# A change to a kernel

A Trainium2 kernel in raw Bass. Each change is traced through the code before it is run; then its result is given, and at the end why.

## The inputs

From the reference program:

~~~python
kernel_name = 'mk_macaron_d1_jaxref_r4_7e7b45'
_drawn_inputs = setup_inputs
def setup_inputs(seed: int=0):
    np.random.seed(seed)
    _w = jnp.asarray
    def _L0_attn_setup():
        import jax, jax.numpy as jnp
        import numpy as np
        DT = 0.01
        DAMP_MIN = 0.0005
        BATCH, SEQ, D_IN, N_STATE = (16, 512, 256, 128)
        key = jax.random.key(seed)
        k1, k2, k3, k4, k5 = jax.random.split(key, 5)
        u = jax.random.normal(k1, (BATCH, SEQ, D_IN), jnp.float32)
        A_real = jnp.minimum(jax.random.normal(k2, (N_STATE,), jnp.float32) * 0.1 - DAMP_MIN, -DAMP_MIN)
        A_imag = jax.random.normal(k3, (N_STATE,), jnp.float32)
        B = jax.random.normal(k4, (N_STATE, D_IN), jnp.float32) * 0.02
        C = jax.random.normal(k5, (D_IN, N_STATE), jnp.float32) * 0.02
        return {'u': u, 'A_real': A_real, 'A_imag': A_imag, 'B': B, 'C': C}
    _L0_attn_in = _L0_attn_setup()
    def _L0_ffn_setup():
        import jax, jax.numpy as jnp
        import numpy as np
        B, S, D, E, F = (2, 512, 256, 8, 1024)
        key = jax.random.key(seed)
        ks = jax.random.split(key, 4)
        return {'hidden_states': jax.random.normal(ks[0], (B, S, D), dtype=jnp.float32), 'Wr': jax.random.normal(ks[1], (D, E), dtype=jnp.float32) * (1.0 / np.sqrt(D)), 'W1': jax.random.normal(ks[2], (E, D, F), dtype=jnp.float32) * (1.0 / np.sqrt(D)), 'b1': jnp.zeros((E, F), dtype=jnp.float32), 'W2': jax.random.normal(ks[3], (E, F, D), dtype=jnp.float32) * (1.0 / np.sqrt(F)), 'b2': jnp.zeros((E, D), dtype=jnp.float32)}
    _L0_ffn_in = _L0_ffn_setup()
    _d = {'L0_attn_u': _L0_attn_in['u'], 'L0_attn_A_real': _L0_attn_in['A_real'], 'L0_attn_A_imag': _L0_attn_in['A_imag'], 'L0_attn_B': _L0_attn_in['B'], 'L0_attn_C': _L0_attn_in['C'], 'L0_ffn_Wr': _L0_ffn_in['Wr'], 'L0_ffn_W1': _L0_ffn_in['W1'], 'L0_ffn_b1': _L0_ffn_in['b1'], 'L0_ffn_W2': _L0_ffn_in['W2'], 'L0_ffn_b2': _L0_ffn_in['b2']}
    _x0 = _d['L0_attn_u']
    _d['L0_attn_u'] = jax.random.normal(jax.random.fold_in(jax.random.key(seed), 1), (1, 4096, 256), dtype=_x0.dtype)
    del _x0
    return _d
def setup_inputs(seed=0):
    import zlib
    import numpy as np
    out = dict(_drawn_inputs(seed))
    spreads = {'L0_ffn_b1': (0.0, 0.279), 'L0_ffn_b2': (0.0, 0.1)}
    factors = {}
    for name, (base, spread) in spreads.items():
        noise = np.random.default_rng([zlib.crc32(name.encode()), seed]).standard_normal(out[name].shape)
        drawn = base * np.exp(spread * noise) if base else spread * noise
        out[name] = jnp.asarray(drawn.astype(out[name].dtype))
    for name, factor in factors.items():
        out[name] = (out[name] * factor).astype(out[name].dtype)
    return out
~~~

## The kernel

This version passes the check below. Parts that the changes do not touch are left out, as marked.

~~~python
from contextlib import ExitStack
import concourse.bass as bass
from concourse import mybir
F32 = mybir.dt.float32
F16 = mybir.dt.float16
BF16 = mybir.dt.bfloat16
I32 = mybir.dt.int32
U32 = mybir.dt.uint32
U8 = mybir.dt.uint8
ALU = mybir.AluOpType
ACT = mybir.ActivationFunctionType
AX = mybir.AxisListType.X
ABSMAX = bass.bass_isa.ReduceOp.absmax
P = 128
T = 4096
D = 256
DC = D // P
E = 8
F = 1024
FC = F // P
N = 128
NJ = T // P
CH = 512
CT = CH // P
NC = T // CH
NT = NJ + E - 1
XS = 5
GR = 8
RING = 6
EPS = 1e-5
DT = 0.01
BIG = 8192.0
SX = 2.0 ** 10
TOP = 2.0 ** 14
HB = float(D)
EXPONENT = 0x7F800000
TINY = 1e-30
WE = DC * F
WB = 2 * WE * 2
LAG = 4
TURNS = NT // RING
AHEAD = 2
def hold(engine, held, sem, value):
    engine.wait_ge(sem, value)
    if not isinstance(value, int):
        engine.sem_inc(held, 1)
def tile(turn, k):
    turn, k = turn + k // RING, k % RING
    return turn * RING + k, k, turn
def over_tiles(engine, step):
    for k in range(RING):
        step(0, k)
    with engine.Fori(1, TURNS) as it:
        for k in range(RING):
            step(it, k)
    for k in range(NT - TURNS * RING):
        step(TURNS, k)
def chunk(turn, k):
    turn, k = turn + k // 2, k % 2
    return turn * 2 + k, k, turn
def before(q, end):
    return not isinstance(q, int) or q < end
def has(q, n):
    return not isinstance(q, int) or q >= n
class Chain:
    def __init__(self, engine, sem, held=None):
        self.engine, self.sem, self.held = engine, sem, held
        self.n = 0
        self.turns = 0
    def link(self, instruction):
        instruction.then_inc(self.sem, 1)
        self.n += 1
        hold(self.engine, self.held, self.sem, self.turns + self.n)
    def over_chunks(self, step):
        start = self.n
        step(0, 0)
        step(0, 1)
        first = self.n - start
        with self.engine.Fori(1, NC // 2 - 1) as it:
            self.turns, self.n = it * first, start
            step(it, 0)
            step(it, 1)
            assert self.n - start == first
        self.turns, self.n = 0, start + first * (NC // 2 - 1)
        step(NC // 2 - 1, 0)
        step(NC // 2 - 1, 1)
def macaron(nc, A):
    u, out = A["L0_attn_u"][0], A["out"][0]
    x1_dram = nc.dram_tensor("x_after_ffn1", [T, D], F32, kind="Internal").ap()
    rec_dram = {ph: nc.dram_tensor(f"records_{ph}", [T, 4], F32, kind="Internal").ap() for ph in (1, 2)}
    x2_dram = nc.dram_tensor("x_after_ssm", [T, D], F32, kind="Internal").ap()
    ctx = ExitStack()
    with ctx:
        def sb(name, shape, dt=F32):
            return ctx.enter_context(nc.sbuf_tensor(name, shape, dt))
        def sem(name):
            return ctx.enter_context(nc.semaphore(name))
        ARENA = 15872
# ... lines 99 to 104 left out
        earlier = sb("earlier", [P, P], BF16)
# ... lines 106 to 115 left out
        ev = sb("ev", [P, 24])
        turn = sb("turn", [P, 2, CH])
        back = sb("back", [P, 2, CH])
        rho = sb("rho", [P, 1])
        state = sb("state", [P, 2])
# ... lines 121 to 126 left out
        wscale = sb("wscale", [P, 2 * E])
# ... lines 128 to 135 left out
        eid = sb("eid", [P, NT], I32)
        def view(at, *shape, dt=F32):
            size = 1
            for s in shape:
                size *= s
            words = size // 2 if dt in (F16, BF16) else size
            assert at + words <= ARENA
            a = big[:, 2 * E * WB + 4 * at:2 * E * WB + 4 * (at + words)].bitcast(dt)
            names = "abcd"[:len(shape)]
            if len(shape) == 1:
                return a
            return a.rearrange("p (" + " ".join(names) + ") -> p " + " ".join(names),
                               **{n: s for n, s in zip(names, shape)})
# ... lines 149 to 151 left out
        sval = view(8192, NJ, 2, NT, dt=BF16)
        q1 = view(9472, NJ, NT, dt=BF16)
        onerow = view(10240, NJ, P, dt=BF16)
        rt = [view(14336 + 256 * k, E * NJ) for k in range(6)]
        hb = [view(k * 1024, FC, P) for k in range(2)]
        hs = [view(2048 + k * 1024, 2, FC, P, dt=F16) for k in range(2)]
        xg = [view(4096 + k * D, D) for k in range(RING)]
        xng = [view(5632 + k * D, D) for k in range(2)]
        xts = [view(6144 + k * 256, 2, DC, P, dt=F16) for k in range(2)]
        og = [view(6656 + k * D, D) for k in range(2)]
        b2b = view(7168, E * D)
        xs = [view(k * CT * D, CT, D) for k in range(XS)]
        uns = [view(5120 + k * CT * D, CT, D) for k in range(2)]
        uts = view(7168, DC, CH)
        xn3 = [view(8192 + k * CT * D, CT, D) for k in range(2)]
        xt3 = view(10240, DC, CH)
        mod = view(11264, 2, CH)
        aa = view(12288, 2, CH)
        zz = view(13312, 2, CH)
        hr = [view(14336 + k * CH, CH) for k in range(2)]
        spare = sb("spare", [P, 1])
        recf = sb("recf", [P, RING, 4])
        gidx = sb("gidx", [P, RING, 2], I32)
        sidx = sb("sidx", [P, RING], I32)
        stats = sb("stats", [P, 4, CT, 6])
        mv = sb("mv", [P, 4, CT, 2])
        ve = sb("ve", [P, 4, CT])
        nm = sb("nm", [P, 2, CT])
        rs = sb("rs", [P, 2, CT])
        nb = sb("nb", [P, 4, CT])
        bank = [ctx.enter_context(nc.psum_tensor(f"bank{k}", [P, 512], F32)) for k in range(8)]
# ... lines 183 to 189 left out
        dve_chain = sem("dve_chain")
        pool_chain = sem("pool_chain")
        pool_held, act_held, dve_held = sem("pool_held"), sem("act_held"), sem("dve_held")
        rho_in = sem("rho_in")
        rho_out = sem("rho_out")
        a_stats = sem("a_stats")
        a_nb = sem("a_nb")
        s_nb = sem("s_nb")
        s_zi = sem("s_zi")
        s_ai = sem("s_ai")
        s_nb3 = sem("s_nb3")
        a_xn = sem("a_xn")
        a_t = sem("a_t")
        a_xt = sem("a_xt")
        a_lg = sem("a_lg")
        a_lgsb = sem("a_lgsb")
        w_max = sem("w_max")
        w_all = sem("w_all")
        w_sc = sem("w_sc")
        w_hi = sem("w_hi")
        w_ws = sem("w_ws")
        w_lo = sem("w_lo")
        b1_max = sem("b1_max")
        b1_all = sem("b1_all")
        inv_done = sem("inv_done")
        S = {}
        for ph in (1, 2):
            S[ph] = {k: sem(f"{k}_{ph}") for k in (
                "diff exps onehot counts rec_ready rec_stored pos row rowused sorted_sb b2in gidx sidx xn turned "
                "xt_hi xt m1 gelu h_hi hsplit m2 o_chain o").split()}
            S[ph]["gath"] = [sem(f"gath{k}_{ph}") for k in range(RING)]
            S[ph]["scat"] = [sem(f"scat{k}_{ph}") for k in range(RING)]
        sx = [sem(f"s_load{k}") for k in range(XS)]
        s_store = [sem(f"s_store{k}") for k in range(XS)]
        s_stats, s_un, s_ut, s_uts, s_g, s_in, s_hr, s_y, s_x2, s_st3, s_xn3, s_t3, s_xt3, s_lg, s_lgsb = (
            sem(n) for n in ("s_stats s_un s_ut s_uts s_g s_in s_hr s_y s_x2 s_st3 s_xn3 s_t3 s_xt3 s_lg "
                             "s_lgsb").split())
        W1 = A["L0_ffn_W1"].rearrange("e (c p) f -> e p c f", p=P)
        W2 = A["L0_ffn_W2"].rearrange("e (c p) d -> e p c d", p=P)
# ... lines 229 to 231 left out
        ENTRY = NC // 2
        def in_slot(k):
            return len(range(k, NT, RING))
        def later(it):
            return not (isinstance(it, int) and it == 0)
        def at(q, n):
            return bass.ds(q * n, n)
        def weight_parts(e, which):
            a = big[:, bass.ds(e * (2 * WB) + which * WB, WB)].bitcast(F16)
            if which == 0:
                a = a.rearrange("p (h w) -> p h w", h=2)
            else:
                a = a.rearrange("p (f h d) -> p h f d", f=FC, h=2)
            return a[:, 0], a[:, 1]
        def raw(e, which):
            a = big[:, bass.ds(e * (2 * WB) + (which + LAG) * WB, WB)].bitcast(F32)
            return a if which == 0 else a.rearrange("p (f d) -> p f d", f=FC)
        braw = view(14336, D)
        craw = view(14592, DC, N)
        b1raw = view(14848, P)[0:E * FC]
        araw = sb("araw", [P, 2])
        NPAR = 6
        block = ctx.enter_context(nc.Block())
        @block.sync
        def _(sp):
            sp.dma_start(araw[:, 0:1], A["L0_attn_A_real"].unsqueeze(1)).then_inc(par_in, 16)
            sp.dma_start(araw[:, 1:2], A["L0_attn_A_imag"].unsqueeze(1)).then_inc(par_in, 16)
            sp.dma_start(braw, A["L0_attn_B"]).then_inc(par_in, 16)
            sp.dma_start(craw, A["L0_attn_C"].rearrange("(c p) n -> p c n", p=P)).then_inc(par_in, 16)
            sp.dma_start(wr[:], A["L0_ffn_Wr"].rearrange("(c p) e -> p c e", p=P)).then_inc(par_in, 16)
            sp.dma_start(b1raw, A["L0_ffn_b1"].rearrange("e (c p) -> (e c) p", p=P)).then_inc(par_in, 16)
            def load_x(turn, k):
                c, k, turn = chunk(turn, k)
                if has(c, 2):
                    sp.wait_ge(a_xn, c - 1)
                sp.dma_start(xc[k], u_chunks[bass.ds(c, 1)].squeeze(0)).then_inc(xload[k], 16)
            def load_weights(turn, k):
                e, k, turn = chunk(turn, k)
                for which, W in enumerate((W1, W2)):
                    sp.dma_start(big[:, bass.ds(e * (2 * WB) + (which + LAG) * WB, WB)].bitcast(F32)
                                 .rearrange("p (c f) -> p c f", c=W.shape[2]),
                                 W[bass.ds(e, 1)].squeeze(0)).then_inc(wload[2 * k + which], 16)
            def entry(turn, k):
                c = chunk(turn, k)[0]
                if before(c, NC - 1):
                    load_weights(turn, k + 1)
                if before(c, NC - 2):
                    load_x(turn, k + 2)
            load_x(0, 0)
            load_weights(0, 0)
            load_x(0, 1)
            Chain(sp, None).over_chunks(entry)
            def load_b2(ph):
                sp.wait_ge(S[ph]["sorted_sb"], 1)
                if ph == 1:
                    sp.wait_ge(w_lo, 2 * E)
                sp.dma_start(b2b, A["L0_ffn_b2"].rearrange("e d -> (e d)").partition_broadcast(P)) \
                    .then_inc(S[ph]["b2in"], 16)
            def store_records(ph):
                sp.wait_ge(S[ph]["rec_ready"], 1)
                sp.dma_start(rec_dram[ph].rearrange("(p j) k -> p j k", p=P), records[:]).then_inc(S[ph]["rec_stored"], 16)
            store_records(1)
            load_b2(1)
            for k in range(RING):
                sp.wait_ge(S[1]["scat"][k], 16 * in_slot(k))
            for c in range(XS):
                sp.dma_start(xs[c], x1_chunks[c]).then_inc(sx[c], 16)
            for c in range(NC):
                sp.wait_ge(s_x2, c + 1)
                sp.dma_start(x2_chunks[c], xs[c % XS]).then_inc(s_store[c % XS], 16)
                new = c - 1 + XS
                if c >= 1 and new < NC:
                    sp.wait_ge(s_store[new % XS], 16 * (new // XS))
                    sp.wait_ge(s_xn3, c)
                    sp.dma_start(xs[new % XS], x1_chunks[new]).then_inc(sx[new % XS], 16)
            store_records(2)
            load_b2(2)
            for k in range(RING):
                sp.wait_ge(S[2]["scat"][k], 16 * in_slot(k))
        @block.gpsimd
        def _(pool):
            chain = Chain(pool, pool_chain, pool_held)
            pool.iota(iota_i[:], [[1, P]], base=0, channel_multiplier=0).then_inc(iota_done, 1)
            pool.iota(part_i[:], [[0, 1]], base=0, channel_multiplier=1).then_inc(iota_done, 1)
            pool.memset(mhalf[:], -0.5).then_inc(iota_done, 1)
            hold(pool, pool_held, iota_done, 3)
            def inv_std(slot, means, to, ready, n, done):
                hold(pool, pool_held, ready, n)
                chain.link(pool.tensor_tensor(to, ve[:, slot, :], mhalf[:], ALU.pow))
                pool.tensor_tensor(nb[:, slot, :], means, to, ALU.mult).then_inc(done, 1)
            def entry_std(turn, k):
                c, k, turn = chunk(turn, k)
                if has(c, 2):
                    hold(pool, pool_held, a_xn, c - 1)
                inv_std(k, nmean[:, at(c, CT)], rstd[:, at(c, CT)], a_stats, c + 1, a_nb)
            def low_parts(turn, k):
                e, k, turn = chunk(turn, k)
                for which in range(2):
                    hi, lo = weight_parts(e, which)
                    hold(pool, pool_held, w_ws, 2 * e + which + 1)
                    pool.tensor_tensor(lo, raw(e, which), hi, ALU.subtract).then_inc(w_lo, 1)
            def entry(turn, k):
                c = chunk(turn, k)[0]
                if before(c, NC - 1):
                    entry_std(turn, k + 1)
                hold(pool, pool_held, w_max, 2 * c + 2)
                pool.partition_all_reduce(wall2[:, k, :], wmax2[:, k, :], P, ABSMAX).then_inc(w_all, 1)
                if has(c, 1):
                    low_parts(turn, k - 1)
            entry_std(0, 0)
            hold(pool, pool_held, rho_in, 1)
            pool.tensor_tensor(ev[:, 13:14], ev[:, 12:13], mhalf[:, 0:1], ALU.pow).then_inc(rho_out, 1)
            chain.over_chunks(entry)
            hold(pool, pool_held, b1_max, 1)
            pool.partition_all_reduce(b1all[:], b1max[:], P, ABSMAX).then_inc(b1_all, 1)
            low_parts(NC // 2 - 1, 1)
            def ffn(ph, src, dst):
                s = S[ph]
                table = src
                hold(pool, pool_held, s["sorted_sb"], 1)
                hold(pool, pool_held, s["rec_stored"], 16)
                if ph == 2:
                    for k in range(XS):
                        hold(pool, pool_held, s_store[k], 16 * len(range(k, NC, XS)))
                else:
                    hold(pool, pool_held, w_lo, 2 * E)
                def fetch(turn, k):
                    q, k, turn = tile(turn, k)
                    if has(q, RING):
                        hold(pool, pool_held, s["o"], q - RING + 1)
                    pool.tensor_copy(gidx[:, k, :], sorti[:, at(q, 1), 0:2].squeeze(1)).then_inc(s["gidx"], 1)
                    hold(pool, pool_held, s["gidx"], q + 1)
                    for to, source, index in ((xg[k], table, 0), (recf[:, k, :], rec_dram[ph], 1)):
                        pool.indirect_dma_start(to, None, source, bass.IndirectOffsetOnAxis(
                            ap=gidx[:, k, index:index + 1].bitcast(U32), axis=0)).then_inc(s["gath"][k], 16)
                def norm(turn, k):
                    q, k, turn = tile(turn, k)
                    if has(q, 2):
                        hold(pool, pool_held, s["turned"], q - 1)
                    hold(pool, pool_held, s["gath"][k], turn * 32 + 32)
                    pool.tensor_scalar(xng[k % 2], xg[k], recf[:, k, 0:1], recf[:, k, 1:2], ALU.add, ALU.mult) \
                        .then_inc(s["xn"], 1)
                def scatter(turn, k):
                    q, k, turn = tile(turn, k)
                    hold(pool, pool_held, s["o"], q + 1)
                    pool.tensor_copy(sidx[:, k:k + 1], sorti[:, at(q, 1), 2:3].squeeze(1)).then_inc(s["sidx"], 1)
                    hold(pool, pool_held, s["sidx"], q + 1)
                    pool.indirect_dma_start(dst, bass.IndirectOffsetOnAxis(ap=sidx[:, k:k + 1].bitcast(U32), axis=0),
                                            og[k % 2], None, bounds_check=T - 1, oob_is_err=False) \
                        .then_inc(s["scat"][k], 16)
                def step(turn, k):
                    q = tile(turn, k)[0]
                    if has(q, AHEAD):
                        norm(turn, k - AHEAD)
                    if has(q, RING):
                        scatter(turn, k - RING)
                    fetch(turn, k)
                over_tiles(pool, step)
                left = NT - TURNS * RING
                for k in range(left - AHEAD, left):
                    norm(TURNS, k)
                for k in range(left - RING, left):
                    scatter(TURNS, k)
            ffn(1, u, x1_dram)
            for c in range(-2, NC + 1):
                if 0 <= c < NC:
                    hold(pool, pool_held, s_zi, c + 1)
                    pool.tensor_tensor(aa[:, 1, :], zz[:, 1, :], back[:, 1, :], ALU.mult).then_inc(s_ai, 1)
                if c + 2 < NC:
                    n = c + 2
                    if n >= 2:
                        hold(pool, pool_held, s_un, n - 1)
                    inv_std(n % 2, nm[:, n % 2, :], rs[:, n % 2, :], s_stats, n + 1, s_nb)
                if c >= 1:
                    d = c - 1
                    if d >= 2:
                        hold(pool, pool_held, s_xn3, d - 1)
                    inv_std(2 + d % 2, nmean[:, d * CT:(d + 1) * CT], rstd[:, d * CT:(d + 1) * CT], s_st3, d + 1, s_nb3)
            ffn(2, x2_dram, out)
        @block.scalar
        def _(act):
            def normalise(slot, src, dst, scales, ready, n, done):
                hold(act, act_held, ready, n)
                for i in range(CT):
                    last = act.activation(dst[:, i, :], src[:, i, :], ACT.Identity, bias=nb[:, slot, i:i + 1],
                                          scale=scales(i))
                last.then_inc(done, 1)
            def entry_rows(turn, k):
                c, k, turn = chunk(turn, k)
                if has(c, 2):
                    hold(act, act_held, a_t, c - 1)
                normalise(k, xc[k], xnc[k], lambda i: rstd[:, bass.ds(c * CT + i, 1)], a_nb, c + 1, a_xn)
            def entry(turn, k):
                c = chunk(turn, k)[0]
                if before(c, NC - 1):
                    entry_rows(turn, k + 1)
                hold(act, act_held, a_t, c + 1)
                if has(c, 1):
                    hold(act, act_held, a_lg, c)
                for d in range(DC):
                    last = act.copy(xtc[:, d, :], bank[2 * k + d][:])
                last.then_inc(a_xt, 1)
                hold(act, act_held, w_sc, c + 1)
                for which in range(2):
                    hi, lo = weight_parts(c, which)
                    src = raw(c, which)
                    scale = wscale[:, bass.ds(c * 2 + which, 1)]
                    if has(c, 2):
                        hold(act, act_held, w_lo, 2 * c + which - LAG + 1)
                    act.activation(hi, src, ACT.Copy, scale=scale).then_inc(w_hi, 1)
                    hold(act, act_held, w_hi, 2 * c + which + 1)
                    act.activation(src, src, ACT.Copy, scale=scale).then_inc(w_ws, 1)
            entry_rows(0, 0)
            Chain(act, None).over_chunks(entry)
            def ffn(ph):
                s = S[ph]
                act.wait_ge(s["diff"], 1)
                act.activation(rt[1], rt[0], ACT.Exp).then_inc(s["exps"], 1)
                act.activation(spare[:], mhalf[:, 0:1], ACT.Gelu)
                act.wait_ge(s["sorted_sb"], 1)
                act.wait_ge(inv_done, 1)
                def step(turn, k):
                    q, k, turn = tile(turn, k)
                    e = act.value_load(eid[0:1, at(q, 1)], min_val=0, max_val=E - 1)
                    for half in range(2):
                        act.wait_ge(s["m1"], q * 2 + half + 1)
                        if half == 0 and (not isinstance(q, int) or q >= 2):
                            act.wait_ge(s["hsplit"], q * 2 - 2)
                        for f in range(half * 4, half * 4 + 4):
                            src = bank[2 * (k % 2) + half][:, (f % 4) * P:(f % 4 + 1) * P]
                            last = act.activation(hb[k % 2][:, f, :], src, ACT.Gelu,
                                                  bias=b1t[:, bass.ds(e * FC + f, 1)], scale=inv1[:, bass.ds(e, 1)])
                        last.then_inc(s["gelu"], 1)
                over_tiles(act, step)
            ffn(1)
            act.activation(spare[:], mhalf[:, 0:1], ACT.Exp)
            for c in range(-2, NC + 2):
                if c >= 2:
                    d3 = c - 2
                    if d3 >= 2:
                        act.wait_ge(s_t3, d3 - 1)
                    normalise(2 + d3 % 2, xs[d3 % XS], xn3[d3 % 2], lambda i: rstd[:, d3 * CT + i:d3 * CT + i + 1],
                              s_nb3, d3 + 1, s_xn3)
                if 0 <= c + 1 < NC:
                    act.wait_ge(s_ut, c + 2)
                    if c >= 0:
                        act.wait_ge(s_g, c + 1)
                    for d in range(DC):
                        last = act.copy(uts[:, d, :], bank[d][:])
                    last.then_inc(s_uts, 1)
                if c >= 2:
                    act.wait_ge(s_t3, d3 + 1)
                    if d3 >= 1:
                        act.wait_ge(s_lg, d3)
                    for d in range(DC):
                        last = act.copy(xt3[:, d, :], bank[2 + d][:])
                    last.then_inc(s_xt3, 1)
                if c + 2 < NC:
                    n = c + 2
# ... lines 491 to 495 left out
        def _(dve):
# ... lines 497 to 513 left out
            dve.tensor_reduce(b1max[:], b1t[:].rearrange("p (e c) -> p e c", c=FC), AX, ALU.max,
                              apply_absolute_value=True).then_inc(b1_max, 1)
            def row_stats(src, k, means, done):
                for i in range(CT):
                    last = dve.bn_stats(stats[:, k, i, :], src[:, i, :])
                link(last)
                for i in range(CT):
                    last = dve.bn_aggr(mv[:, k, i, :], stats[:, k, i, :])
                link(last)
                dve.tensor_scalar(means, mv[:, k, :, 0], -1.0, None, ALU.mult)
                dve.tensor_scalar(ve[:, k, :], mv[:, k, :, 1], EPS, None, ALU.add).then_inc(done, 1)
            def entry_stats(turn, k):
                c, k, turn = chunk(turn, k)
                dve.wait_ge(xload[k], turn * 16 + 16)
                if has(c, 2):
                    dve.wait_ge(a_nb, c - 1)
                row_stats(xc[k], k, nmean[:, at(c, CT)], a_stats)
            def entry_logits(turn, k):
                c, k, turn = chunk(turn, k)
                dve.wait_ge(a_lg, c + 1)
                dve.tensor_copy(logits[:, at(c, CT), :],
                                bank[6 + k][:, 0:CT * E].rearrange("p (i e) -> p i e", e=E)).then_inc(a_lgsb, 1)
            def entry(turn, k):
                c = chunk(turn, k)[0]
                if before(c, NC - 1):
                    entry_stats(turn, k + 1)
                for which in range(2):
                    dve.wait_ge(wload[2 * k + which], turn * 16 + 16)
                    dve.tensor_reduce(wmax2[:, k, which:which + 1],
                                      big[:, bass.ds(c * (2 * WB) + (which + LAG) * WB, WB)].bitcast(F32),
                                      AX, ALU.max, apply_absolute_value=True).then_inc(w_max, 1)
                if has(c, 1):
                    entry_logits(turn, k - 1)
                two = at(c, 2)
                dve.wait_ge(w_all, c + 1)
                link(dve.tensor_scalar(wall[:, two], wall2[:, k, :], TINY, None, ALU.max))
                link(dve.tensor_scalar(wpow[:, two].bitcast(I32), wall[:, two].bitcast(I32), EXPONENT, None,
                                       ALU.bitwise_and))
                link(dve.reciprocal(wscale[:, two], wpow[:, two]))
                dve.tensor_scalar(wscale[:, two], wscale[:, two], TOP, None, ALU.mult).then_inc(w_sc, 1)
            entry_stats(0, 0)
            col = lambda k: ev[:, k:k + 1]
            link(dve.tensor_scalar(ev[:, 0:2], araw[:], DT / 2, None, ALU.mult))
            dve.tensor_scalar(col(2), col(0), -1.0, 1.0, ALU.mult, ALU.add)
            dve.tensor_scalar(col(3), col(0), 1.0, None, ALU.add)
            link(dve.tensor_tensor(col(4), col(1), col(1), ALU.mult))
            dve.scalar_tensor_tensor(col(5), col(2), col(2), col(4), ALU.mult, ALU.add)
            link(dve.scalar_tensor_tensor(col(6), col(3), col(2), col(4), ALU.mult, ALU.subtract))
            dve.reciprocal(col(7), col(5))
            link(dve.tensor_tensor(col(8), col(2), col(3), ALU.add))
# ... lines 564 to 587 left out
            def readout():
                tmp = aa
                dve.tensor_scalar(tmp[:, 0, :], turn[:, 1, :], col(15), None, ALU.mult)
                link(dve.tensor_scalar(tmp[:, 1, :], turn[:, 0, :], col(15), None, ALU.mult))
                dve.scalar_tensor_tensor(back[:, 0, :], turn[:, 0, :], col(14), tmp[:, 0, :], ALU.mult, ALU.subtract)
                dve.scalar_tensor_tensor(back[:, 1, :], turn[:, 1, :], col(14), tmp[:, 1, :], ALU.mult, ALU.add)
                link(dve.memset(state[:], 0.0))
# ... lines 595 to 605 left out
            def route(ph):
# ... lines 607 to 622 left out
                dve.tensor_tensor(swap(onehot), rev[:].unsqueeze(1).to_broadcast([P, NJ, E]), over_e(first),
                                  ALU.is_equal).then_inc(s["onehot"], 1)
                dve.tensor_tensor(je(rt[0]), logits[:], over_e(top), ALU.subtract).then_inc(s["diff"], 1)
                if ph == 1:
                    product_scales()
# ... lines 628 to 683 left out
            def ffn(ph):
                s = S[ph]
                dve.wait_ge(s["sorted_sb"], 1)
                if ph == 1:
                    readout()
                dve.wait_ge(s["b2in"], 16)
                def expert(q):
                    return dve.value_load(eid[0:1, at(q, 1)], min_val=0, max_val=E - 1)
                def split_x(turn, k):
                    q, k, turn = tile(turn, k)
                    dve.wait_ge(s["turned"], q + 1)
                    if has(q, 2):
                        dve.wait_ge(s["m1"], q * 2 - 2)
                    src = bank[6 + k % 2][:, 0:DC * P].rearrange("p (c t) -> p c t", c=DC)
                    dve.tensor_scalar(xts[k % 2][:, 0], src, SX, None, ALU.mult).then_inc(s["xt_hi"], 1)
                    dve.wait_ge(s["xt_hi"], q + 1)
                    dve.scalar_tensor_tensor(xts[k % 2][:, 1], src, SX, xts[k % 2][:, 0], ALU.mult, ALU.subtract) \
                        .then_inc(s["xt"], 1)
                def split_h(turn, k):
                    q, k, turn = tile(turn, k)
                    e = expert(q)
                    if has(q, 2):
                        dve.wait_ge(s["m2"], q - 1)
                    for half in range(2):
                        f = slice(4 * half, 4 * half + 4)
                        dve.wait_ge(s["gelu"], q * 2 + half + 1)
                        sc = hscale[:, bass.ds(e, 1)]
                        dve.tensor_scalar(hs[k % 2][:, 0, f, :], hb[k % 2][:, f, :], sc, None, ALU.mult) \
                            .then_inc(s["h_hi"], 1)
                        dve.wait_ge(s["h_hi"], q * 2 + half + 1)
                        dve.scalar_tensor_tensor(hs[k % 2][:, 1, f, :], hb[k % 2][:, f, :], sc,
                                                 hs[k % 2][:, 0, f, :], ALU.mult, ALU.subtract).then_inc(s["hsplit"], 1)
                def result(turn, k):
                    _, before_k, before_turn = tile(turn, k - 2)
                    q, k, turn = tile(turn, k)
                    e = expert(q)
                    dve.wait_ge(s["m2"], q + 1)
                    if has(q, 2):
                        dve.wait_ge(s["scat"][before_k], before_turn * 16 + 16)
                    o, acc = og[k % 2], bank[4 + k % 2]
                    i2 = inv2[:, bass.ds(e, 1)]
                    dve.scalar_tensor_tensor(o, acc[:, D:2 * D], i2, b2b[:, bass.ds(e * D, D)], ALU.mult, ALU.add) \
                        .then_inc(s["o_chain"], 1)
                    dve.wait_ge(s["o_chain"], q * 2 + 1)
                    dve.scalar_tensor_tensor(o, acc[:, 0:D], i2, o, ALU.mult, ALU.add).then_inc(s["o_chain"], 1)
                    dve.wait_ge(s["o_chain"], q * 2 + 2)
                    dve.scalar_tensor_tensor(o, o, recf[:, k, 2:3], xg[k], ALU.mult, ALU.add).then_inc(s["o"], 1)
                def step(turn, k):
                    q = tile(turn, k)[0]
                    if not isinstance(q, int) or q + 2 < NT:
                        split_x(turn, k + 2)
                    if not isinstance(q, int) or q + 1 < NT:
                        split_h(turn, k + 1)
                    result(turn, k)
                split_x(0, 0)
                split_x(0, 1)
                split_h(0, 0)
                over_tiles(dve, step)
            route(1)
            ffn(1)
            for c in range(-2, NC + 3):
                if c >= 3:
                    b = c - 3
                    dve.wait_ge(s_lg, b + 1)
                    dve.tensor_copy(logits[:, b * CT:(b + 1) * CT, :],
                                    bank[5][:, 0:CT * E].rearrange("p (i e) -> p i e", e=E)).then_inc(s_lgsb, 1)
                if 0 <= c < NC:
                    g = bank[4]
                    dve.wait_ge(s_g, c + 1)
                    dve.tensor_tensor(mod[:, 0, :], g[:], turn[:, 0, :], ALU.mult)
                    dve.scalar_tensor_tensor(mod[:, 1, :], g[:], -1.0, turn[:, 1, :], ALU.mult, ALU.mult) \
                        .then_inc(s_in, 1)
                    dve.wait_ge(s_in, c + 1)
                    dve.tensor_tensor_scan(zz[:, 1, :], rho[:].to_broadcast([P, CH]), mod[:, 1, :],
                                           state[:, 1:2], ALU.mult, ALU.add).then_inc(s_zi, 1)
                    link(dve.tensor_tensor_scan(zz[:, 0, :], rho[:].to_broadcast([P, CH]), mod[:, 0, :], state[:, 0:1],
                                                ALU.mult, ALU.add))
                    dve.wait_ge(s_zi, c + 1)
                    zr, zi = zz[:, 0, CH - 1:CH], zz[:, 1, CH - 1:CH]
                    cl, sl = turn[:, 0, CH - 1:CH], turn[:, 1, CH - 1:CH]
                    dve.tensor_tensor(ev[:, 20:21], zi, sl, ALU.mult)
                    dve.tensor_tensor(ev[:, 21:22], zr, sl, ALU.mult)
                    link(dve.tensor_tensor(aa[:, 0, :], zz[:, 0, :], back[:, 0, :], ALU.mult))
                    dve.scalar_tensor_tensor(state[:, 0:1], zr, cl, ev[:, 20:21], ALU.mult, ALU.subtract)
                    dve.scalar_tensor_tensor(state[:, 1:2], zi, cl, ev[:, 21:22], ALU.mult, ALU.add)
                    if c >= 2:
                        dve.wait_ge(s_y, c - 1)
                    dve.wait_ge(s_ai, c + 1)
                    dve.tensor_tensor(hr[c % 2], aa[:, 0, :], aa[:, 1, :], ALU.subtract).then_inc(s_hr, 1)
                    dve.wait_ge(s_hr, c + 1)
                if c + 2 < NC:
                    n = c + 2
                    dve.wait_ge(sx[n % XS], 16 * (n // XS) + 16)
                    if n >= 2:
                        dve.wait_ge(s_nb, n - 1)
                    row_stats(xs[n % XS], n % 2, nm[:, n % 2, :], s_stats)
                if 1 <= c <= NC:
                    b = c - 1
# ... lines 782 to 789 left out
                    row_stats(xs[b % XS], 2 + b % 2, nmean[:, b * CT:(b + 1) * CT], s_st3)
            dve.wait_ge(s_lgsb, NC)
            route(2)
            ffn(2)
        @block.tensor
        def _(pe):
# ... lines 796 to 800 left out
            pe.transpose(bank[5][:, 0:E * FC], b1raw, ident[0:E * FC, 0:E * FC]).then_inc(par_t, 1)
            def turn_rows(src, banks, done):
                for d in range(DC):
                    for i in range(CT):
                        last = pe.transpose(banks[d][:, i * P:(i + 1) * P], src[:, i, d * P:(d + 1) * P], ident[:])
                last.then_inc(done, 1)
            def route_logits(src, dst, done):
                for i in range(CT):
                    for d in range(DC):
                        last = pe.matmul(dst[:, i * E:(i + 1) * E], src[:, d, i * P:(i + 1) * P], wr[:, d, :],
                                         start=(d == 0), stop=(d == DC - 1))
                last.then_inc(done, 1)
            def entry(turn, k):
                c = chunk(turn, k)[0]
                pe.wait_ge(a_xn, c + 1)
                if has(c, 2):
                    pe.wait_ge(a_xt, c - 1)
                turn_rows(xnc[k], bank[2 * k:2 * k + 2], a_t)
                pe.wait_ge(a_xt, c + 1)
                if has(c, 2):
                    pe.wait_ge(a_lgsb, c - 1)
                route_logits(xtc, bank[6 + k][:, 0:CT * E], a_lg)
            Chain(pe, None).over_chunks(entry)
            def route(ph):
                s = S[ph]
                onehot = rt[3][:, 0:E * NJ // 2].bitcast(BF16)
                pe.wait_ge(s["onehot"], 1)
                pe.matmul(bank[5][:, 0:256], earlier[:], onehot, start=True, stop=True)
                pe.matmul(bank[5][:, 256:512], ones[:], onehot, start=True, stop=True).then_inc(s["counts"], 1)
                pe.wait_ge(s["pos"], 1)
                for g in range(NJ // GR):
                    pe.wait_ge(s["row"], g + 1)
                    for i in range(GR):
                        j = GR * g + i
                        last = pe.matmul(bank[4][:, 0:2 * NT], onerow[:, j, :], sval[:, j, :, :].rearrange("p a b -> p (a b)"),
                                         start=(j == 0), stop=(j == NJ - 1))
                    last.then_inc(s["rowused"], 1)
                pe.wait_ge(s["sorted_sb"], 1)
            def ffn(ph):
                s = S[ph]
                def turn_tile(turn, k):
                    q, k, turn = tile(turn, k)
                    pe.wait_ge(s["xn"], q + 1)
                    if has(q, 2):
                        pe.wait_ge(s["xt"], q - 1)
                    for d in range(DC):
                        last = pe.transpose(bank[6 + k % 2][:, d * P:(d + 1) * P], xng[k % 2][:, d * P:(d + 1) * P],
                                            ident[:])
                    last.then_inc(s["turned"], 1)
                def expert(q):
                    e = pe.value_load(eid[0:1, at(q, 1)], min_val=0, max_val=E - 1)
                    return pe.snap(e * (2 * WB))
# ... lines 853 to 887 left out
                def step(turn, k):
                    q = tile(turn, k)[0]
                    w = expert(q)
                    if not isinstance(q, int) or q + 1 < NT:
                        w_next = expert(q + 1)
                    if not isinstance(q, int) or q + 2 < NT:
                        turn_tile(turn, k + 2)
                    if not isinstance(q, int) or q + 1 < NT:
                        product1(turn, k + 1, w_next)
                    product2(turn, k, w)
                turn_tile(0, 0)
                turn_tile(0, 1)
                product1(0, 0, expert(0))
                over_tiles(pe, step)
            route(1)
            ffn(1)
            for c in range(-1, NC + 2):
                if 0 <= c < NC:
                    pe.wait_ge(s_uts, c + 1)
                    if c >= 1:
                        pe.wait_ge(s_in, c)
                    for d in range(DC):
                        last = pe.matmul(bank[4][:], bt[:, d, :], uts[:, d, :], start=(d == 0), stop=(d == DC - 1))
                    last.then_inc(s_g, 1)
                if c + 1 < NC:
                    n = c + 1
                    pe.wait_ge(s_un, n + 1)
                    if n >= 1:
                        pe.wait_ge(s_uts, n)
                    turn_rows(uns[n % 2], bank[0:2], s_ut)
                if c >= 2:
                    b = c - 2
                    pe.wait_ge(s_xn3, b + 1)
                    if b >= 1:
                        pe.wait_ge(s_xt3, b)
                    turn_rows(xn3[b % 2], bank[2:4], s_t3)
                if 1 <= c <= NC:
                    b = c - 1
                    pe.wait_ge(s_hr, b + 1)
                    if b >= 1:
                        pe.wait_ge(s_x2, b)
                    for i in range(CT):
                        last = pe.matmul(bank[6 + i // 2][:, (i % 2) * D:(i % 2 + 1) * D],
                                         hr[b % 2][:, i * P:(i + 1) * P], ct[:], start=True, stop=True)
                    last.then_inc(s_y, 1)
                if c >= 2:
                    b = c - 2
                    pe.wait_ge(s_xt3, b + 1)
                    if b >= 1:
                        pe.wait_ge(s_lgsb, b)
                    route_logits(xt3, bank[5][:, 0:CT * E], s_lg)
            route(2)
            ffn(2)
INPUTS = ("L0_attn_u L0_attn_A_real L0_attn_A_imag L0_attn_B L0_attn_C L0_ffn_Wr L0_ffn_W1 L0_ffn_b1 L0_ffn_W2 "
          "L0_ffn_b2").split()
def kernel(**inputs):
    import concourse.bacc as bacc
    import numpy as np
    from concourse.bass_utils import run_bass_kernel_spmd
    nc = bacc.Bacc("TRN2", target_bir_lowering=False, num_devices=1)
    arrays = {name: np.ascontiguousarray(inputs[name]) for name in INPUTS}
    aps = {name: nc.dram_tensor(name, a.shape, F32, kind="ExternalInput").ap() for name, a in arrays.items()}
    aps["out"] = nc.dram_tensor("out", (1, T, D), F32, kind="ExternalOutput").ap()
    macaron(nc, aps)
    return run_bass_kernel_spmd(nc, [arrays], core_ids=[0]).results[0]["out"]
~~~

## The check

Each version is built for the chip and then run in the instruction-level simulator with its race detector on. The run must end, and the outputs must be finite and agree with the reference within bounds. A version can fail by a data race, a semaphore race, a deadlock, NaN or inf, wrong values, a read of memory that it has not written, or a refusal by the build. The simulator fills memory that was never written with NaN and refuses most reads of bytes that still belong to an earlier tile. The race detector takes semaphore waits and drains, with what follows from them, as order. Queue order serves between TensorE's matmuls and transposes, except in the row-tile case below; on another engine it does not order a compute instruction's write after an earlier compute instruction's read, whatever the distance. It also counts as data races, when nothing orders them, two engines on one PSUM bank and 32-partition quadrant, reads included; two matmuls from different row tiles of one tiling mode into one bank and quadrant; and two Pool instructions in which different Q7 cores both read or both write the same 16 partitions, the cores being counted from each operand's start partition. A wait on an engine's compute instruction covers its earlier compute instructions. Most reads of SBUF or PSUM bytes last written under another tensor's name are refused, padding included.

## Change 1, to the kernel above

~~~diff
--- before.py
+++ after.py
@@ -24,6 +24,7 @@
 CT = CH // P
 NC = T // CH
 NT = NJ + E - 1
+LATE = 4
 XS = 5
 GR = 8
 RING = 6
@@ -169,6 +170,7 @@
         aa = view(12288, 2, CH)
         zz = view(13312, 2, CH)
         hr = [view(14336 + k * CH, CH) for k in range(2)]
+        gs = view(15360, CH)
         spare = sb("spare", [P, 1])
         recf = sb("recf", [P, RING, 4])
         gidx = sb("gidx", [P, RING, 2], I32)
@@ -196,7 +198,8 @@
         a_nb = sem("a_nb")
         s_nb = sem("s_nb")
         s_zi = sem("s_zi")
-        s_ai = sem("s_ai")
+        s_zr = sem("s_zr")
+        s_ar = sem("s_ar")
         s_nb3 = sem("s_nb3")
         a_xn = sem("a_xn")
         a_t = sem("a_t")
@@ -209,6 +212,9 @@
         w_hi = sem("w_hi")
         w_ws = sem("w_ws")
         w_lo = sem("w_lo")
+        w_lo_dve = sem("w_lo_dve")
+        s_gs = sem("s_gs")
+        s_mi = sem("s_mi")
         b1_max = sem("b1_max")
         b1_all = sem("b1_all")
         inv_done = sem("inv_done")
@@ -243,6 +249,8 @@
             else:
                 a = a.rearrange("p (f h d) -> p h f d", f=FC, h=2)
             return a[:, 0], a[:, 1]
+        def pool_splits(k, which):
+            return {(0, 0): 0, (1, 0): 1, (1, 1): 2}.get((k, which))
         def raw(e, which):
             a = big[:, bass.ds(e * (2 * WB) + (which + LAG) * WB, WB)].bitcast(F32)
             return a if which == 0 else a.rearrange("p (f d) -> p f d", f=FC)
@@ -284,7 +292,8 @@
             def load_b2(ph):
                 sp.wait_ge(S[ph]["sorted_sb"], 1)
                 if ph == 1:
-                    sp.wait_ge(w_lo, 2 * E)
+                    sp.wait_ge(w_lo, 3 * E // 2)
+                    sp.wait_ge(w_lo_dve, E // 2)
                 sp.dma_start(b2b, A["L0_ffn_b2"].rearrange("e d -> (e d)").partition_broadcast(P)) \
                     .then_inc(S[ph]["b2in"], 16)
             def store_records(ph):
@@ -327,8 +336,11 @@
             def low_parts(turn, k):
                 e, k, turn = chunk(turn, k)
                 for which in range(2):
+                    n = pool_splits(k, which)
+                    if n is None:
+                        continue
                     hi, lo = weight_parts(e, which)
-                    hold(pool, pool_held, w_ws, 2 * e + which + 1)
+                    hold(pool, pool_held, w_ws, turn * 3 + n + 1)
                     pool.tensor_tensor(lo, raw(e, which), hi, ALU.subtract).then_inc(w_lo, 1)
             def entry(turn, k):
                 c = chunk(turn, k)[0]
@@ -354,7 +366,8 @@
                     for k in range(XS):
                         hold(pool, pool_held, s_store[k], 16 * len(range(k, NC, XS)))
                 else:
-                    hold(pool, pool_held, w_lo, 2 * E)
+                    hold(pool, pool_held, w_lo, 3 * E // 2)
+                    hold(pool, pool_held, w_lo_dve, E // 2)
                 def fetch(turn, k):
                     q, k, turn = tile(turn, k)
                     if has(q, RING):
@@ -395,13 +408,18 @@
             ffn(1, u, x1_dram)
             for c in range(-2, NC + 1):
                 if 0 <= c < NC:
-                    hold(pool, pool_held, s_zi, c + 1)
-                    pool.tensor_tensor(aa[:, 1, :], zz[:, 1, :], back[:, 1, :], ALU.mult).then_inc(s_ai, 1)
+                    hold(pool, pool_held, s_zr, c + 1)
+                    pool.tensor_tensor(aa[:, 0, :], zz[:, 0, :], back[:, 0, :], ALU.mult).then_inc(s_ar, 1)
                 if c + 2 < NC:
                     n = c + 2
                     if n >= 2:
                         hold(pool, pool_held, s_un, n - 1)
                     inv_std(n % 2, nm[:, n % 2, :], rs[:, n % 2, :], s_stats, n + 1, s_nb)
+                if 0 <= c + 1 < NC:
+                    hold(pool, pool_held, s_gs, c + 2)
+                    if c >= 0:
+                        hold(pool, pool_held, s_zi, c + 1)
+                    pool.tensor_tensor(mod[:, 1, :], gs, turn[:, 1, :], ALU.mult).then_inc(s_mi, 1)
                 if c >= 1:
                     d = c - 1
                     if d >= 2:
@@ -436,11 +454,15 @@
                     hi, lo = weight_parts(c, which)
                     src = raw(c, which)
                     scale = wscale[:, bass.ds(c * 2 + which, 1)]
+                    n = pool_splits(k, which)
                     if has(c, 2):
-                        hold(act, act_held, w_lo, 2 * c + which - LAG + 1)
+                        if n is None:
+                            hold(act, act_held, w_lo_dve, turn)
+                        else:
+                            hold(act, act_held, w_lo, turn * 3 + n - 2)
                     act.activation(hi, src, ACT.Copy, scale=scale).then_inc(w_hi, 1)
-                    hold(act, act_held, w_hi, 2 * c + which + 1)
-                    act.activation(src, src, ACT.Copy, scale=scale).then_inc(w_ws, 1)
+                    if n is not None:
+                        act.activation(src, src, ACT.Copy, scale=scale).then_inc(w_ws, 1)
             entry_rows(0, 0)
             Chain(act, None).over_chunks(entry)
             def ffn(ph):
@@ -466,6 +488,11 @@
             ffn(1)
             act.activation(spare[:], mhalf[:, 0:1], ACT.Exp)
             for c in range(-2, NC + 2):
+                if 0 <= c < NC:
+                    act.wait_ge(s_g, c + 1)
+                    if c >= 1:
+                        act.wait_ge(s_mi, c)
+                    act.copy(gs, bank[4][:]).then_inc(s_gs, 1)
                 if c >= 2:
                     d3 = c - 2
                     if d3 >= 2:
@@ -544,6 +571,11 @@
                                       AX, ALU.max, apply_absolute_value=True).then_inc(w_max, 1)
                 if has(c, 1):
                     entry_logits(turn, k - 1)
+                if k == 1:
+                    hi, lo = weight_parts(c - 1, 1)
+                    dve.wait_ge(w_hi, 2 * c)
+                    dve.scalar_tensor_tensor(lo, raw(c - 1, 1), wscale[:, bass.ds(c * 2 - 1, 1)], hi,
+                                             ALU.mult, ALU.subtract).then_inc(w_lo_dve, 1)
                 two = at(c, 2)
                 dve.wait_ge(w_all, c + 1)
                 link(dve.tensor_scalar(wall[:, two], wall2[:, k, :], TINY, None, ALU.max))
@@ -741,35 +773,35 @@
                 over_tiles(dve, step)
             route(1)
             ffn(1)
-            for c in range(-2, NC + 3):
-                if c >= 3:
-                    b = c - 3
+            for c in range(-2, NC + LATE):
+                if c >= LATE:
+                    b = c - LATE
                     dve.wait_ge(s_lg, b + 1)
                     dve.tensor_copy(logits[:, b * CT:(b + 1) * CT, :],
                                     bank[5][:, 0:CT * E].rearrange("p (i e) -> p i e", e=E)).then_inc(s_lgsb, 1)
                 if 0 <= c < NC:
                     g = bank[4]
                     dve.wait_ge(s_g, c + 1)
-                    dve.tensor_tensor(mod[:, 0, :], g[:], turn[:, 0, :], ALU.mult)
-                    dve.scalar_tensor_tensor(mod[:, 1, :], g[:], -1.0, turn[:, 1, :], ALU.mult, ALU.mult) \
-                        .then_inc(s_in, 1)
+                    dve.tensor_tensor(mod[:, 0, :], g[:], turn[:, 0, :], ALU.mult).then_inc(s_in, 1)
                     dve.wait_ge(s_in, c + 1)
+                    dve.tensor_tensor_scan(zz[:, 0, :], rho[:].to_broadcast([P, CH]), mod[:, 0, :], state[:, 0:1],
+                                           ALU.mult, ALU.add).then_inc(s_zr, 1)
+                    dve.wait_ge(s_mi, c + 1)
                     dve.tensor_tensor_scan(zz[:, 1, :], rho[:].to_broadcast([P, CH]), mod[:, 1, :],
                                            state[:, 1:2], ALU.mult, ALU.add).then_inc(s_zi, 1)
-                    link(dve.tensor_tensor_scan(zz[:, 0, :], rho[:].to_broadcast([P, CH]), mod[:, 0, :], state[:, 0:1],
-                                                ALU.mult, ALU.add))
+                    dve.wait_ge(s_zr, c + 1)
                     dve.wait_ge(s_zi, c + 1)
                     zr, zi = zz[:, 0, CH - 1:CH], zz[:, 1, CH - 1:CH]
                     cl, sl = turn[:, 0, CH - 1:CH], turn[:, 1, CH - 1:CH]
                     dve.tensor_tensor(ev[:, 20:21], zi, sl, ALU.mult)
                     dve.tensor_tensor(ev[:, 21:22], zr, sl, ALU.mult)
-                    link(dve.tensor_tensor(aa[:, 0, :], zz[:, 0, :], back[:, 0, :], ALU.mult))
-                    dve.scalar_tensor_tensor(state[:, 0:1], zr, cl, ev[:, 20:21], ALU.mult, ALU.subtract)
-                    dve.scalar_tensor_tensor(state[:, 1:2], zi, cl, ev[:, 21:22], ALU.mult, ALU.add)
+                    link(dve.tensor_tensor(aa[:, 1, :], zz[:, 1, :], back[:, 1, :], ALU.mult))
+                    dve.scalar_tensor_tensor(state[:, 0:1], zr, cl, ev[:, 20:21], ALU.mult, ALU.add)
+                    dve.scalar_tensor_tensor(state[:, 1:2], zi, cl, ev[:, 21:22], ALU.mult, ALU.subtract)
                     if c >= 2:
                         dve.wait_ge(s_y, c - 1)
-                    dve.wait_ge(s_ai, c + 1)
-                    dve.tensor_tensor(hr[c % 2], aa[:, 0, :], aa[:, 1, :], ALU.subtract).then_inc(s_hr, 1)
+                    dve.wait_ge(s_ar, c + 1)
+                    dve.tensor_tensor(hr[c % 2], aa[:, 0, :], aa[:, 1, :], ALU.add).then_inc(s_hr, 1)
                     dve.wait_ge(s_hr, c + 1)
                 if c + 2 < NC:
                     n = c + 2
@@ -901,21 +933,28 @@
                 over_tiles(pe, step)
             route(1)
             ffn(1)
-            for c in range(-1, NC + 2):
+            for c in range(-1, NC + 3):
                 if 0 <= c < NC:
                     pe.wait_ge(s_uts, c + 1)
                     if c >= 1:
                         pe.wait_ge(s_in, c)
+                        pe.wait_ge(s_gs, c)
                     for d in range(DC):
                         last = pe.matmul(bank[4][:], bt[:, d, :], uts[:, d, :], start=(d == 0), stop=(d == DC - 1))
                     last.then_inc(s_g, 1)
+                if c >= 3:
+                    b = c - 3
+                    pe.wait_ge(s_xt3, b + 1)
+                    if b >= 1:
+                        pe.wait_ge(s_lgsb, b)
+                    route_logits(xt3, bank[5][:, 0:CT * E], s_lg)
                 if c + 1 < NC:
                     n = c + 1
                     pe.wait_ge(s_un, n + 1)
                     if n >= 1:
                         pe.wait_ge(s_uts, n)
                     turn_rows(uns[n % 2], bank[0:2], s_ut)
-                if c >= 2:
+                if 2 <= c < NC + 2:
                     b = c - 2
                     pe.wait_ge(s_xn3, b + 1)
                     if b >= 1:
@@ -930,12 +969,6 @@
                         last = pe.matmul(bank[6 + i // 2][:, (i % 2) * D:(i % 2 + 1) * D],
                                          hr[b % 2][:, i * P:(i + 1) * P], ct[:], start=True, stop=True)
                     last.then_inc(s_y, 1)
-                if c >= 2:
-                    b = c - 2
-                    pe.wait_ge(s_xt3, b + 1)
-                    if b >= 1:
-                        pe.wait_ge(s_lgsb, b)
-                    route_logits(xt3, bank[5][:, 0:CT * E], s_lg)
             route(2)
             ffn(2)
 INPUTS = ("L0_attn_u L0_attn_A_real L0_attn_A_imag L0_attn_B L0_attn_C L0_ffn_Wr L0_ffn_W1 L0_ffn_b1 L0_ffn_W2 "
~~~

### Trace

**Step 1. Hunks in order.**
- `LATE = 4` is added.
- `gs = view(15360, CH)`: 512 fp32 words in the arena.
- Semaphores: `s_ai` goes; `s_zr`, `s_ar`, `w_lo_dve`, `s_gs`, `s_mi` come.
- `pool_splits(k, which)`: (0,0), (1,0), (1,1) get 0, 1, 2; (0,1) gets None.
- sp `load_b2(1)` and Pool `ffn(1)`: `w_lo` 12 plus `w_lo_dve` 4, instead of 16.
- Pool `low_parts`: skips (0,1) and waits `w_ws` at `turn * 3 + n + 1`.
- Pool state-space loop: writes `aa[:, 0]` instead of `aa[:, 1]`, and also `mod[:, 1]` from `gs`.
- Act `entry`: new wait counts, no wait on `w_hi`, and the in-place scaling only where n is not None.
- Act state-space loop: `act.copy(gs, bank[4][:])`.
- DVE `entry`: makes the low part of (c-1, 1) when k is 1.
- DVE state-space loop: only `mod[:, 0]` from bank 4; signs altered; logits one trip later.
- PE loop: one trip longer, `s_gs` wait, `route_logits` moved.

**Step 2. Does `gs` fit, and who holds its bytes?** 15360 + 512 = 15872 = ARENA, so the view's assert holds. The words are those of `rt[4]` and `rt[5]` (15360 to 15872), while `hr` ends at 15360. Act's first write comes after `act.wait_ge(s["sorted_sb"], 1)` in `ffn(1)`. The readers of `rt[4]` and `rt[5]` are in left-out lines of `route`. On the other side, `route(2)` follows DVE's wait for `s_mi` 8, and Pool's increment of it follows its reads of `gs`. Nothing printed contradicts the placement.

**Step 3. Do the weight counts agree?** Pool makes three low parts for every two experts: 12 in all. DVE makes one at each odd c: 4. Act at c=2 (turn 1), which 0, n 0 waits `w_lo` 1, the low part of (0,0). At c=3, which 1, n 2 it waits 3. At c=2, which 1 it waits `w_lo_dve` 1, the low part of (0,1). At c=7 (turn 3), n 2 it waits 9, which is (5,1). Raw (c-2, which) is the slot that hi (c, which) enters, because `LAG` is 4, so each wait names the right reader. DVE at c=1 waits `w_hi` 2, both hi parts of expert 0, and reads `wscale` column 1; at c=7 it waits 14 and reads column 13. Those columns are right for experts 0 and 6, and that raw data stays unscaled. `w_hi` 2c needs `w_sc` c, which DVE gave one entry earlier, so no cycle forms through that wait.

**Step 4. What did the removed `w_hi` wait order?** The remaining Act code for (0,0) is:
`act.activation(hi, src, ACT.Copy, scale=scale).then_inc(w_hi, 1)` and then `act.activation(src, src, ACT.Copy, scale=scale).then_inc(w_ws, 1)`.
The first reads all 8192 bytes of `src` on each partition; the second writes the same bytes. Formerly `hold(act, act_held, w_hi, 2 * c + which + 1)` stood between them. Could another wait cover it? The two instructions are now neighbours, with only the Python `if n is not None` between. The `w_lo` wait stands before the first one. Queue order is all that remains, and the check does not take queue order on this engine as ordering a write after an earlier read. The pair occurs at c=0, which 0, again at every k=1 entry, and in the Fori body. This is an unordered write after a read in SBUF, on every schedule.

**Step 5. Who reads bank 4 now?** PE writes it and increments `s_g`. At trip c, Act has `act.wait_ge(s_g, c + 1)`, from c=1 `act.wait_ge(s_mi, c)`, then `act.copy(gs, bank[4][:])`. DVE has `dve.wait_ge(s_g, c + 1)` and then reads `g[:]` into `mod[:, 0, :]`. At c=0 both wait for `s_g` 1 alone. Does Act wait `s_in` 1 first? No such line exists. Does DVE wait `s_gs` 1 first? Its `s_mi` wait, which would imply that, comes after its read. At c=4 Act waits `s_mi` 4, which carries only earlier trips. Both engines therefore read all four quadrants of one bank unordered. The Trainium skill's PSUM page counts ScalarE read against VectorE read as a collision. A second fault of the same kind follows. PE's overwrite is guarded by `s_in` c and `s_gs` c; the hazard is between the two readers.

**Step 6. Does the sign algebra hold?** `mod[:, 1]` is now +g·turn1, so zz1 is the negative of the old one. State 0 becomes zr·cl + zi·sl, state 1 becomes zi·cl − zr·sl, and hr becomes aa0 + aa1. Each is the old expression with zi and state 1 negated, and zero as the initial state is unaffected. The values agree.

**Step 7. Are the Pool operands ordered?** Pool writes `aa[:, 0]` after `s_zr` c+1. DVE's previous read of aa, for hr, precedes that scan and is covered by `dve.wait_ge(s_hr, c + 1)` at the previous trip. `mod[:, 1]` for trip c+1 is written after `s_zi` c+1, so its last reader is done; `gs` is rewritten only after `s_mi` c. All Pool operands lie in SBUF, so the engine rule on PSUM is met.

**Step 8. Can the state-space loop stall?** Pool at c=-1 holds `s_gs` 1, which Act gives at c=0 after `s_g` 1; PE gives that after `s_uts` 1, from Act's c=-1. DVE at c=0 waits `s_mi` 1, already on its way. A middle trip, c=3: PE's logits for b=0 need `s_xt3` 1 from Act at c=2; DVE copies them at c=4, and PE asks for `s_lgsb` 1 at c=4. At the end, PE's c=10 handles b=7 and DVE's c=11 copies it, with range end NC + LATE = 12. No cycle appears.

**Step 9. Left-out lines.** PE's `product1` and `product2` and parts of the DVE `route` are partly left out.

**Step 10. Weighing.** Step 4 is met first, at the first expert, and holds on every schedule: `src` is overwritten after an unawaited read. Step 5 adds two unordered readers of bank 4 later in the run. Both are data races. Counts, signs and progress look sound, so the forecast is a data race, reported at the in-place scaling of the weights.

Verdict before the run: it fails with a data race (chance of passing: 3 in 100).

### Result

The version failed with a data race.

~~~text
PsumBankConflict: PSUM bank conflict (core 0): Activation READ(bank4) and the earlier DVE READ(bank4) both use PSUM bank 4, partitions 0-31, and nothing orders them: the earlier instruction is DVE instruction #637 and engine Activation is only synchronized with DVE instructions through #636.
Prior Instruction I-5652 : DVE TensorTensor wait:S[s_g]>=1 out=[dt.float32@weights_arena_set+44032:[[48640, 128], [1, 512]]] in=[dt.float32@bank4_set:[[512, 128], [1, 512]], dt.float32@turn_set:[[1024, 128], [1, 512]]] op=AluOpType.mult  update:S[s_in]++1
Current Instruction I-2823 : ACT TensorCopy wait:S[s_g]>=1 out=[dt.float32@weights_arena_set+48128:[[48640, 128], [1, 512]]] in=[dt.float32@bank4_set:[[512, 128], [1, 512]]]  update:S[s_gs]++1
~~~

## Trying a fix

Step 5 found it: Activation I-2823 is the `gs` copy, DVE I-5652 is #637, both released by `s_g` 1 on bank 4. Act must await `s_in`, which DVE's read already increments. Step 4's write after read, unnamed by the message, gets its `w_hi` wait back.

~~~diff
--- before.py
+++ after.py
@@ -463,4 +463,5 @@
                     act.activation(hi, src, ACT.Copy, scale=scale).then_inc(w_hi, 1)
                     if n is not None:
+                        hold(act, act_held, w_hi, 2 * c + which + 1)
                         act.activation(src, src, ACT.Copy, scale=scale).then_inc(w_ws, 1)
             entry_rows(0, 0)
@@ -493,4 +494,5 @@
                     if c >= 1:
                         act.wait_ge(s_mi, c)
+                    act.wait_ge(s_in, c + 1)
                     act.copy(gs, bank[4][:]).then_inc(s_gs, 1)
                 if c >= 2:
~~~

`s_in` c+1 follows DVE's bank 4 read, so the readers are in order, and PE's `s_gs` wait keeps DVE's next read later. DVE's `s_in` at trip c needs Act only up to trip c-1, so no cycle forms. `w_hi` still rises once for each hi part, so its count is 2c + which + 1. Left-out lines and faults hidden behind the first one remain the main risk. Chance of passing: 85 in 100.

The patched version passed the check.

The pass confirms that `s_in` c + 1 orders the two bank 4 readers without a deadlock; the patched version was not run on a chip. That wait cures the fault and gives up the overlap of the `gs` copy with DVE's `mod[:, 0]` read. The restored `w_hi` wait is order that the failing run did not ask for, and takes back one wait that the change had removed.

## Why change 1 failed

The deciding rule, stated by the check and the message, is that two engines on one PSUM bank and quadrant need order even when both read. The original kernel had no such pair: DVE made both `mod` products from bank 4, and Act did not read it there.

A run on a chip could go wrong: the Trainium skill's PSUM page measures ScalarE read with VectorE read on one bank and quadrant as `PSUM_COLLISION` with mostly wrong reader data when the accesses overlap.

The trace in hindsight. The forecast of a data race was right, but its leading cause was not the one reported; step 5 found the real pair and step 10 ranked it second.

Step 4's "an unordered write after a read in SBUF, on every schedule" is not borne out as a failure of this check: the failing run went through the weight entry without `w_hi` waits on Act and reported bank 4 instead. Why no report named the two neighbouring activations is not shown. The patched version has that wait again, so its pass says nothing on the point.

Step 10 is false in "reported at the in-place scaling of the weights": the report is bank 4 at the loop's first `s_g`.

The pass of the patched version also settles, for the check, the arena overlap that step 2 left to unseen `route` lines, the counts of step 3 and the signs of step 6. It bears out step 8's finding of no stall, with one more wait in that loop than step 8 traced.

To carry over. When an added instruction makes a second engine read a PSUM bank in the same 32-partition quadrant, look for order between the two readers themselves, by a direct wait or through another engine. That both wait on the producer's semaphore does not order them.
